# A change to a kernel

A Trainium2 kernel in raw Bass. Each change is traced through the code before it is run; then its result is given, and at the end why.

## The inputs

The reference program's inputs, by name, type and shape:

~~~text
x: float32 [64, 64, 128]
ctx_1024: float32 [64, 64, 128]
mask_Bx1x1xS2_bk0: bool [64, 1, 1, 64]
L0_xattn_Wq: float32 [128, 128]
L0_xattn_bq: float32 [128]
L0_xattn_Wk: float32 [128, 128]
L0_xattn_bk: float32 [128]
L0_xattn_Wv: float32 [128, 128]
L0_xattn_bv: float32 [128]
L0_ffn_Wr: float32 [8, 128]
L0_ffn_Wg: float32 [8, 128, 128]
L0_ffn_Wu: float32 [8, 128, 128]
L0_ffn_Wd: float32 [8, 128, 128]
L0_ffn_Sg: float32 [128, 128]
L0_ffn_Su: float32 [128, 128]
L0_ffn_Sd: float32 [128, 128]
L1_xattn_Wq: float32 [128, 128]
L1_xattn_bq: float32 [128]
L1_xattn_Wk: float32 [128, 128]
L1_xattn_bk: float32 [128]
L1_xattn_Wv: float32 [128, 128]
L1_xattn_bv: float32 [128]
L1_xattn_Wo: float32 [128, 128]
L1_xattn_bo: float32 [128]
L1_xattn_m_k: float32 [1, 64, 128]
L1_xattn_m_v: float32 [1, 64, 128]
L1_ffn_Wqkv: float32 [384, 128]
L1_ffn_bqkv: float32 [384]
L1_ffn_Wo: float32 [128, 128]
L1_ffn_bo: float32 [128]
L1_ffn_g1: float32 [128]
L1_ffn_be1: float32 [128]
L1_ffn_g2: float32 [128]
L1_ffn_be2: float32 [128]
L1_ffn_Wg: float32 [8, 128]
L1_ffn_W1: float32 [8, 128, 512]
L1_ffn_b1: float32 [8, 512]
L1_ffn_W2: float32 [8, 512, 128]
L1_ffn_b2: float32 [8, 128]
~~~

## The kernel

This version passes the check below. Parts that the changes do not touch are left out, as marked.

~~~python
from contextlib import ExitStack
import numpy as np
import concourse.bass as bass
from concourse import mybir
ALU = mybir.AluOpType
ACT = mybir.ActivationFunctionType
AX = mybir.AxisListType
F32 = mybir.dt.float32
BF16 = mybir.dt.bfloat16
U8 = mybir.dt.uint8
P = 128
S = 64
B = 64
N = B * S
T = N // P
GT = 4
GW = GT * P
G = T // GT
EPS = 1e-5
H = 16
DK = P // H
M = 64
# ... lines 23 to 28 stand in the diff
C_BQ, C_BK, C_XBQ, C_XBK, C_MBQ, C_MBK, C_HEAD = range(7)
C_HEAD4 = C_HEAD + 16
NCOLS = C_HEAD4 + 4
def wait(eng, sem, value):
    if isinstance(value, int) and value <= 0:
        return
    eng.wait_ge(sem, value)
def program(nc, x, ctxT, maskrow, wA, wB, wC, memT, mem, wF, w1, w2, b1, b2, rows, cols, out):
    with ExitStack() as ctx:
        def sb(name, shape, dt=F32):
            return ctx.enter_context(nc.sbuf_tensor(name, shape, dt))
        def sem(name):
            return ctx.enter_context(nc.semaphore(name))
        def pair(name):
            return [sem(f"{name}{i}") for i in range(2)]
        bank = ctx.enter_context(nc.psum_tensor("bank", [P, 8, 512], F32))
        X = sb("X", [P, T, P])
        wA_s = sb("wA_s", [P, 3, P])
        rows_s = sb("rows_s", [P, NROWS, P])
        cols_s = sb("cols_s", [P, NCOLS])
        ident = sb("ident", [P, P])
        neghalf = sb("neghalf", [P, GT])
        st = sb("st", [P, 2, GT, 6])
        lsum = sb("lsum", [P, 2, GT, 2])
        ldif = sb("ldif", [P, 2, GT])
        mean = sb("mean", [P, 2, GT])
        ve = sb("ve", [P, 2, GT])
        rstd = sb("rstd", [P, 2, GT])
        xn = sb("xn", [P, 2, GT, P])
        xnT = sb("xnT", [P, 2, GW])
        ctxb = sb("ctxb", [P, 2, GW])
        qT = sb("qT", [P, 2, GW])
        kT = sb("kT", [P, 2, GW])
        vS = sb("vS", [P, 2, GT, P])
        mx = sb("mx", [P, 2, GT])
        ss = sb("ss", [P, 2, GT, S])
        pbd = sb("pbd", [P, 2, GT, P])
        pT = sb("pT", [P, 2, GT, P])
        rs = sb("rs", [P, 2, GT])
        ri = sb("ri", [P, 2, GT])
        NE = E + 1
        big = sb("big", [P, E * 4 * P])
# ... lines 71 to 74 left out
        desc = sb("desc", [P, GT, E])
        le = sb("le", [P, 2, GT, E])
        r8 = [sb(f"r8{i}", [P, GT, E]) for i in range(4)]
        r1 = [sb(f"r1{i}", [P, GT]) for i in range(6)]
        comb = sb("comb", [P, 2, GT, E])
        th = sb("th", [P, 2, GW])
        ga = sb("ga", [P, 2, GW])
        hT = sb("hT", [P, 2, GW])
# ... lines 83 to 94 left out
        csub = sb("csub", [P, 2, 4, P])
# ... lines 96 to 102 left out
        x3 = nc.dram_tensor("x3", (N, P), F32, kind="Internal").ap()
        x3_t = x3.rearrange("(t p) d -> p t d", p=P)
        wF_s = sb("wF_s", [P, 4 * P + E])
        at = [0]
        def part(shape):
            n = int(np.prod(shape))
            v = arena[:, at[0]:at[0] + n]
            at[0] += n
            names = "abcd"[:len(shape)]
            return v.rearrange(f"p ({' '.join(names)}) -> p {' '.join(names)}", **dict(zip(names, shape)))
        xg = part([2, GT, P])
        dbq = sb("dbq", [P, 4])
        q4 = part([2, H4, GW])
        v4 = sb("v4", [P, 2, GT, H4 * (D4 + 1)])
        dmx = sb("dmx", [P, 2, 8])
        dsub = part([2, 8, S])
# ... lines 119 to 132 stand in the diff
        id_zero, id_ready, const_ready = sem("id_zero"), sem("id_ready"), sem("const_ready")
# ... lines 134 to 147 stand in the diff
            for part in ahead:
                part(0, 0, 0)
            def call(g, par, half, half1, last=False):
                def nxt(k):
                    if not last:
                        ahead[k](g + 1, 1 - par, half1)
                main(g, par, half, nxt)
            call(0, 0, 0, 0)
            with eng.Fori(0, (G - 2) // 2) as i:
# ... lines 157 to 205 stand in the diff
                i = nc.tensor.transpose(bank[:, 0, t * P:(t + 1) * P], xn[:, par, t, :], ident[:])
            i.then_inc(n["tr"], 1)
        block = ctx.enter_context(nc.Block())
        @block.sync
        def _(sp):
# ... lines 211 to 213 left out
            def a_load(g, par, half):
# ... lines 215 to 217 left out
                sp.dma_start(ctxb[:, par, :], ctxT[:, bass.ds(g * GW, GW)]).then_inc(a["ctx"][par], 16)
            steps(sp, [a_load], lambda g, par, half, nxt: nxt(0))
            sp.dma_start(wB_s[:], wB).then_inc(wB_in, 16)
            sp.dma_start(wC_s[:], wC.rearrange("p (i d) -> p i d", i=4)).then_inc(wC_in, 16)
# ... lines 222 to 227 stand in the diff
                sp.dma_start(ctxb[:, par, :], ctxT[:, bass.ds(g * GW, GW)]).then_inc(c["ctx"][par], 16)
            def c_store(g, par, half, nxt):
                nxt(0)
                sp.wait_ge(c["xo"], g + 1)
# ... lines 232 to 239 stand in the diff
            def rows_of(dram, g, n):
# ... lines 241 to 259 stand in the diff
        @block.gpsimd
        def _(pool):
            nc.gpsimd.memset(ident[:], 0.0).then_inc(id_zero, 1)
            pool.wait_ge(id_zero, 1)
            nc.gpsimd.affine_select(out=ident[:], in_=ident[:], compare_op=ALU.not_equal, fill=1.0, base=0,
                                    pattern=[[-1, P]], channel_multiplier=1).then_inc(id_ready, 1)
            nc.gpsimd.memset(neghalf[:], -0.5).then_inc(const_ready, 1)
            nc.gpsimd.memset(pbd[:], 0.0).then_inc(const_ready, 1)
# ... lines 268 to 273 stand in the diff
            pool.wait_ge(const_ready, 3)
            for n in (a, b, c):
                steps(pool, [lambda g, par, half: pool_rstd(pool, n, g, par)], lambda g, par, half, nxt: nxt(0))
            pool.wait_ge(c["s"], 16 * G)
            nc.gpsimd.memset(dP[:], 0.0).then_inc(d["const"], 1)
# ... lines 279 to 293 stand in the diff
                dve.wait_ge(a["x"][par], 16 * (half + 1))
                layer_norm_rows(dve, a, g, par)
# ... lines 296 to 300 left out
            def a_main(g, par, half, nxt):
                dve.wait_ge(a["s"], g + 1)
                s = bank[:, 4, 0:GT * S].rearrange("p (t k) -> p t k", t=GT)
                nc.vector.tensor_reduce(mx[:, par, :], s, AX.X, ALU.max).then_inc(a["mx"], 1)
                dve.wait_ge(a["mx"], g + 1)
                wait(dve, a["exp"], g - 1)
                nc.vector.tensor_tensor(ss[:, par], s, mx[:, par, :].unsqueeze(2).to_broadcast([P, GT, S]),
# ... lines 308 to 318 stand in the diff
                    i = nc.vector.scalar_tensor_tensor(xt, bank[:, 6, t * P:(t + 1) * P], ri[:, par, t:t + 1], xt,
                                                       ALU.mult, ALU.add)
                i.then_inc(a["xo"], 1)
# ... lines 322 to 326 left out
            def b_logits(g, par, half):
                lg = bank[:, 1, 0:GT * E].rearrange("p (t e) -> p t e", t=GT)
                dve.wait_ge(b["logit"], g + 1)
                nc.vector.tensor_reduce(r1[0][:], lg, AX.X, ALU.max).then_inc(b["lmax"], 1)
# ... lines 331 to 336 left out
                def then(i):
                    step[0] += 1
                    i.then_inc(b["route"], 1)
                    dve.wait_ge(b["route"], ROUTE * g + step[0])
# ... lines 341 to 363 left out
                nc.vector.scalar_tensor_tensor(rest, one2, 0.5, e8, ALU.mult, ALU.mult).then_inc(b["route"], 1)
                dve.wait_ge(b["route"], ROUTE * g + ROUTE)
                nc.vector.tensor_tensor(comb[:, par], rest, spread(r), ALU.mult).then_inc(b["comb"], 1)
# ... lines 367 to 376 left out
                        nc.vector.scalar_tensor_tensor(xt, o, 0.5, xt, ALU.mult, ALU.add).then_inc(b["acc"], 1)
# ... lines 378 to 421 left out
                def part(g, par, half):
                    dve.wait_ge(c["qT"], g + 1)
                    wait(dve, c["s"], 16 * (g - 1))
                    for h in range(8 * k, 8 * k + 8):
                        i = nc.vector.tensor_scalar(qx[:, par, :, h * S:(h + 1) * S],
                                                    qT[:, par, :].rearrange("p (b s) -> p b s", b=NB),
                                                    cols_s[:, C_HEAD + h:C_HEAD + h + 1], None, ALU.mult)
                    if k:
                        i.then_inc(c["qx"], 1)
                return part
            def c_value(k):
                def part(g, par, half):
                    dve.wait_ge(c["v"], 2 * g + k + 1)
                    wait(dve, c["pv"], 16 * (g - 1))
                    nb = NB // 2
                    v = v1[0:S, par, k * nb:(k + 1) * nb, :].rearrange("p b (h d) -> p b h d", h=H)
                    bias = rows_s[0:S, R_XBV, :].rearrange("p (h d) -> p h d", h=H).unsqueeze(1)
                    for n in range(nb):
                        i = nc.vector.tensor_tensor(
                            v[:, n, :, 0:DK], bank[0:S, 0, n * P:(n + 1) * P].rearrange("p (h d) -> p h d", h=H),
                            rows_s[0:S, R_XBV, :].rearrange("p (h d) -> p h d", h=H), ALU.add)
                    i.then_inc(c["vS"], 1)
# ... lines 444 to 468 left out
                    nc.vector.tensor_reduce(cmx[:, j % 2, :], s, AX.X, ALU.max).then_inc(c["mx"], 1)
# ... lines 470 to 497 left out
            def d_value(g, par, half):
                dve.wait_ge(d["v"], g + 1)
                wait(dve, d["pv"], 4 * (g - 1))
                bias = rows_s[:, R_QKVBV, :].rearrange("p (h d) -> p h d", h=H4)
                for t in range(GT):
                    i = nc.vector.tensor_tensor(
# ... lines 504 to 509 stand in the diff
                    dve.wait_ge(d["s"], 2 * g + m + 1)
                    nc.vector.tensor_reduce(dmx[:, m, :], s, AX.X, ALU.max).then_inc(d["mx"], 1)
                    dve.wait_ge(d["mx"], 2 * g + m + 1)
                    wait(dve, d["exp"], 2 * g + m - 1)
# ... lines 514 to 519 stand in the diff
                    nc.vector.reciprocal(drv[:, m].rearrange("p (h t) -> p h t", h=2), o[:, :, :, D4]).then_inc(d["rv"], 1)
                    dve.wait_ge(d["rv"], 2 * g + m + 1)
                    wait(dve, d["otr"], g)
                    for h in range(2):
                        i = nc.vector.tensor_tensor(
                            dOa[:, :, (2 * m + h) * D4:(2 * m + h + 1) * D4], o[:, h, :, 0:D4],
# ... lines 526 to 586 stand in the diff
                act.wait_ge(a["tr"], g + 1)
                wait(act, a["q"], g - 1)
                nc.scalar.copy(xnT[:, par, :], bank[:, 0, :]).then_inc(a["xnT"], 1)
                act.wait_ge(a["k"], g + 1)
                nc.scalar.activation(kT[:, par, :], bank[:, 2, :], ACT.Identity,
                                     bias=cols_s[:, C_BK:C_BK + 1]).then_inc(a["kT"], 1)
            def a_qT(g, par, half):
                act.wait_ge(a["q"], g + 1)
                nc.scalar.activation(qT[:, par, :], bank[:, 1, :], ACT.Identity,
                                     bias=cols_s[:, C_BQ:C_BQ + 1]).then_inc(a["qT"], 1)
# ... lines 597 to 683 left out
            def d_qT(g, par, half):
# ... lines 685 to 688 left out
                                             scale=cols_s[:, C_HEAD4 + h:C_HEAD4 + h + 1])
                i.then_inc(d["qT"], 1)
# ... lines 691 to 696 stand in the diff
                    wait(act, d["ptr"], 4 * (g - 1) + 2 * m + 2)
                    for n in range(2):
                        h = slice(n * S, (n + 1) * S)
# ... lines 700 to 705 stand in the diff
                    wait(act, d["pv"], w - 1)
                    nc.scalar.copy(cPT[:, h % 2, :], bank[:, 6 + h % 2, :]).then_inc(d["pT"], 1)
# ... lines 708 to 710 left out
                wait(act, d["wo"], g)
                nc.scalar.copy(cOT[:], bank[:, 2, :]).then_inc(d["oT"], 1)
                nxt(1)
            nc.scalar.activation(dbq[:], cols_s[:, C_HEAD4:C_HEAD4 + 4], ACT.Copy,
# ... lines 715 to 742 stand in the diff
                pe.wait_ge(a["xn"], g + 1)
                wait(pe, a["xnT"], g)
                transpose_xn(pe, a, g, par)
                pe.wait_ge(a["ctx"][par], 16 * (half + 1))
# ... lines 747 to 798 left out
                def down(u):
                    w, pu = NE * g + u, (par + u) % 2
                    pe.wait_ge(b["h"], w + 1)
                    wait(pe, b["acc"], w - 1)
                    for t in range(GT):
                        i = nc.tensor.matmul(bank[:, 6 + pu, t * P:(t + 1) * P], hT[:, pu, t * P:(t + 1) * P],
                                             wdown[:, u, :], start=True, stop=True)
                    i.then_inc(b["down"], 1)
# ... lines 807 to 839 left out
                def part(g, par, half):
                    pe.wait_ge(c["kT"], g + 1)
                    if k:
                        pe.wait_ge(c["vS"], 2 * g + 1)
                    for n in range(NB // 2):
                        m = (k * NB // 2 + n) * S
                        i = nc.tensor.matmul(bank[0:S, 0, n * P:(n + 1) * P], ctxb[:, par, m:m + S], wC_s[:, 2, :],
                                             start=True, stop=True)
                    i.then_inc(c["v"], 1)
# ... lines 849 to 948 left out
            def d_turn(g, par, half):
# ... lines 950 to 955 left out
                nc.tensor.matmul(bank[:, 0, :], wF_s[:, P:2 * P], xnT[:, par, :], start=True, stop=True).then_inc(d["k"], 1)
            def d_v(g, par, half):
                pe.wait_ge(d["qT"], g + 1)
                for t in range(GT):
# ... lines 960 to 965 stand in the diff
                for m in range(2):
                    for h in range(2):
                        for t in range(GT):
                            for n in range(2):
                                k = (2 * t + n) * S
                                i = nc.tensor.matmul(
# ... lines 972 to 982 stand in the diff
                                             v4[:, par, t, h * (D4 + 1):(h + 1) * (D4 + 1)], start=True, stop=True)
                    i.then_inc(d["pv"], 1)
# ... lines 985 to 1002 left out
                for t in range(GT):
                    i = nc.tensor.matmul(bank[:, 3, t * P:(t + 1) * P], cOT[:, t * P:(t + 1) * P], wF_s[:, 3 * P:4 * P],
                                         start=True, stop=True)
# ... lines 1006 to 1064 stand in the diff
    a = {k: np.asarray(v) for k, v in inputs.items()}
    cat = lambda parts: np.ascontiguousarray(np.concatenate([p.reshape(P, -1) for p in parts], axis=1))
    bqkv = a["L1_ffn_bqkv"].reshape(3, P)
    arrays = {
# ... lines 1069 to 1075 left out
        "memT": np.ascontiguousarray(a["L1_xattn_m_k"][0].T),
        "mem": np.ascontiguousarray(a["L1_xattn_m_v"][0]),
# ... lines 1078 to 1084 stand in the diff
            a["L1_ffn_be1"], a["L1_ffn_g2"], a["L1_ffn_be2"]]).reshape(1, -1), (P, NROWS * P))),
        "cols": np.ascontiguousarray(np.stack([a["L0_xattn_bq"], a["L0_xattn_bk"], a["L1_xattn_bq"],
# ... lines 1087 to 1099 left out
~~~

## The check

Each version is built for the chip and then run in the instruction-level simulator with its race detector on. The run must end, and the outputs must be finite and agree with the reference within bounds. A version can fail by a data race, a semaphore race, a deadlock, NaN or inf, wrong values, a read of memory that it has not written, or a refusal by the build. The simulator fills memory that was never written with NaN and refuses most reads of bytes that still belong to an earlier tile. The race detector takes semaphore waits and drains, with what follows from them, as order. Queue order serves between TensorE's matmuls and transposes, except in the row-tile case below; on another engine it does not order a compute instruction's write after an earlier compute instruction's read, whatever the distance. It also counts as data races, when nothing orders them, two engines on one PSUM bank and 32-partition quadrant, reads included; two matmuls from different row tiles of one tiling mode into one bank and quadrant; and two Pool instructions in which different Q7 cores both read or both write the same 16 partitions, the cores being counted from each operand's start partition. A wait on an engine's compute instruction covers its earlier compute instructions. Most reads of SBUF or PSUM bytes last written under another tensor's name are refused, padding included.

## Change 1, to the kernel above

~~~diff
--- before.py
+++ after.py
@@ -23,6 +23,7 @@
 VW = DK + 1
 NEG = -1e30
 E = 8
+NT = T + E
 WQ, WK, WV = range(3)
 R_BV, R_XBV, R_XBO, R_QKVBV, R_BO, R_G1, R_BE1, R_G2, R_BE2 = range(9)
 NROWS = 9
@@ -119,14 +120,37 @@
         dP = part([16, P])
         drv = sb("drv", [P, 2, 8])
         dOa = sb("dOa", [P, GT, P])
-        z = sb("z", [P, GT, P])
+        z = ss[:].rearrange("p i t k -> p (i t k)").rearrange("p (t d) -> p t d", t=GT)
         ys = xg
-        mT = sb("mT", [P, GW])
-        b1_s = sb("b1_s", [P, 4 * E])
-        b2_s = sb("b2_s", [P, P])
+        yT = ga[:, 1, :]
+        mall = sb("mall", [P, T, E])
+        xs = nc.dram_tensor("xs", (NT * P, P), F32, kind="Internal").ap()
+        os = nc.dram_tensor("os", (NT * P, P), F32, kind="Internal").ap()
+        b1_s = part([E * 4 * P])
+        b2_s = hT[:].rearrange("p i w -> p (i w)")
+        before = sb("before", [P, P])
+        ones = sb("ones", [P, 2 * P])
+        zero = sb("zero", [P, P])
+        starts_i = sb("starts_i", [P, T], mybir.dt.int32)
+        starts = sb("starts", [P, T])
+        tiles_i = sb("tiles_i", [P, NT], mybir.dt.int32)
+        tiles = sb("tiles", [P, NT])
+        flat = csub[:].rearrange("p i u k -> p (i u k)")
+        cum, cumx, pos = [flat[:, i * E * T:(i + 1) * E * T].rearrange("p (e t) -> p e t", e=E) for i in range(3)]
+        big8 = th[:, 0, 0:NT * E].rearrange("p (j e) -> p j e", e=E)
+        n8 = [sb(f"n8{i}", [P, E]) for i in range(5)]
+        slotf = sb("slotf", [P, T])
+        slot = sb("slot", [P, T], mybir.dt.uint32)
+        tef = sb("tef", [P, NT])
+        te = sb("te", [P, NT], mybir.dt.int32)
+        xe = [xn[:, i, 0, :] for i in range(2)]
+        xeT = [xnT[:, i, 0:P] for i in range(2)]
+        he = [q4[:, i, 0, :] for i in range(2)]
+        heT = [q4[:, i, 1, :] for i in range(2)]
+        oe = [xn[:, i, 1, :] for i in range(2)]
         w1_s = big
         w2_s = part([E * 4 * P])
-        h4 = q4
+        og = big[:].rearrange("p (t d) -> p t d", t=T)
         yo = vS
         xr = pbd
         w_in = sem("w_in")
@@ -134,14 +158,20 @@
         def sems(prefix, names, **more):
             return {n: sem(f"{prefix}_{n}") for n in names.split()} | more
         wB_in, wC_in = sem("wB_in"), sem("wC_in")
-        LN = "bn ln rstd xn tr xnT "
-        a = sems("a", LN + "q k v qT kT vS s mx sub exp sum ri ptr pT o xo", x=pair("a_x"), ctx=pair("a_ctx"))
-        b = sems("b", LN + "logit lmax lsub lexp route comb gate up tanh act h down acc")
+        stats, scales = sem("stats"), sem("scales")
+        LN = "xn tr xnT "
+        a = sems("a", LN + "q k v qT kT vS s mx sub exp ri ptr pT o xo", ln=stats, rstd=scales, past=0,
+                 x=pair("a_x"), ctx=pair("a_ctx"))
+        b = sems("b", LN + "logit lmax lsub lexp route comb gate up tanh act h down acc", ln=stats, rstd=scales, past=G)
         c = sems("c", LN + "q k v mask qT kT vS s mx sub exp ptr pT pv oc bt rv on otr oT wo xa xo const memrow qx",
-                 ctx=pair("c_ctx"))
-        d = sems("d", LN + "q k v qT kT vS s mx sub exp ptr pT pv rv on otr oT wo z zb lg normed const bq", x=pair("d_x"))
-        dn = sems("dn", LN)
-        e = sems("e", LN + "ys logit route mtr mT bias yb up h down acc lg normed y", out=pair("e_out"), x=pair("e_x"))
+                 ln=stats, rstd=scales, past=2 * G, ctx=pair("c_ctx"))
+        d = sems("d", "ln rstd xnT q k v qT kT vS s mx sub exp ptr pT pv rv on otr oT wo z lg normed const bq ytr yT logit route ycopy",
+                 past=0, x=pair("d_x"))
+        dn = sems("dn", "ln rstd xn tr", past=0)
+        m = sems("m", "tr xT h hb htr hT up o", x=pair("m_x"), out=pair("m_out"))
+        r_step, r_sums, slots_ready = sem("r_step"), sem("r_sums"), sem("slots_ready")
+        xs_zero, xs_in, io_ready = sem("xs_zero"), sem("xs_in"), sem("io_ready")
+        e = sems("e", "add lg normed y", ln=stats, rstd=scales, past=3 * G, x=pair("e_x"), out=pair("e_out"), rows=pair("e_rows"))
         x3_out, wF_in = sem("x3_out"), sem("wF_in")
         x_t = x.rearrange("(t p) d -> p t d", p=P)
         def steps(eng, ahead, main):
@@ -157,49 +187,51 @@
                 call(2 * i + 1, 1, i, i + 1)
                 call(2 * i + 2, 0, i + 1, i + 1)
             call(G - 1, 1, (G - 1) // 2, None, last=True)
-        def layer_norm_stats(dve, done, g, par):
+        def tile_steps(eng, step):
+            for j in range(2):
+                step(j, j, 0, NT - j)
+            with eng.Fori(1, NT // 2 - 1) as i:
+                for j in range(2):
+                    step(2 * i + j, j, i, 3)
+            for j in range(NT - 2, NT):
+                step(j, j % 2, j // 2, NT - j)
+        def layer_norm_stats(dve, n, g, par, src):
+            def then(i, k):
+                i.then_inc(n["ln"], 1)
+                dve.wait_ge(n["ln"], 5 * (g + n["past"]) + k)
+            for t in range(GT):
+                i = nc.vector.bn_stats(st[:, par, t, :], src(t))
+            then(i, 1)
             even, odd = st[:, par, :, 1:3], st[:, par, :, 4:6]
             nc.vector.tensor_tensor(lsum[:, par], even, odd, ALU.add)
-            nc.vector.tensor_tensor(ldif[:, par], even[:, :, 0], odd[:, :, 0], ALU.subtract).then_inc(done, 1)
-            dve.wait_ge(done, 4 * g + 1)
+            then(nc.vector.tensor_tensor(ldif[:, par], even[:, :, 0], odd[:, :, 0], ALU.subtract), 2)
             nc.vector.tensor_scalar(mean[:, par], lsum[:, par, :, 0], 0.5, None, ALU.mult)
-            nc.vector.tensor_tensor(ldif[:, par], ldif[:, par], ldif[:, par], ALU.mult).then_inc(done, 1)
-            dve.wait_ge(done, 4 * g + 2)
-            nc.vector.scalar_tensor_tensor(ve[:, par], ldif[:, par], P / 4.0, lsum[:, par, :, 1],
-                                           ALU.mult, ALU.add).then_inc(done, 1)
-            dve.wait_ge(done, 4 * g + 3)
-            nc.vector.tensor_scalar(ve[:, par], ve[:, par], 1.0 / P, EPS, ALU.mult, ALU.add).then_inc(done, 1)
+            then(nc.vector.tensor_tensor(ldif[:, par], ldif[:, par], ldif[:, par], ALU.mult), 3)
+            then(nc.vector.scalar_tensor_tensor(ve[:, par], ldif[:, par], P / 4.0, lsum[:, par, :, 1],
+                                                ALU.mult, ALU.add), 4)
+            nc.vector.tensor_scalar(ve[:, par], ve[:, par], 1.0 / P, EPS, ALU.mult, ALU.add).then_inc(n["ln"], 1)
+            dve.wait_ge(n["rstd"], g + n["past"] + 1)
         def layer_norm_rows(dve, n, g, par, src=lambda g, t: X[:, g * GT + t, :]):
-            for t in range(GT):
-                i = nc.vector.bn_stats(st[:, par, t, :], src(g, t))
-            i.then_inc(n["bn"], 1)
-            dve.wait_ge(n["bn"], g + 1)
-            layer_norm_stats(dve, n["ln"], g, par)
-            dve.wait_ge(n["rstd"], g + 1)
+            layer_norm_stats(dve, n, g, par, lambda t: src(g, t))
             wait(dve, n["tr"], g - 1)
             for t in range(GT):
                 i = nc.vector.tensor_scalar(xn[:, par, t, :], src(g, t), mean[:, par, t:t + 1],
                                             rstd[:, par, t:t + 1], ALU.subtract, ALU.mult)
             i.then_inc(n["xn"], 1)
         def layer_norm_affine(dve, n, g, par, src, out_rows, r_gain, r_bias):
-            for t in range(GT):
-                i = nc.vector.bn_stats(st[:, par, t, :], src(t))
-            i.then_inc(n["bn"], 1)
-            dve.wait_ge(n["bn"], g + 1)
-            layer_norm_stats(dve, n["ln"], g, par)
-            dve.wait_ge(n["rstd"], g + 1)
+            layer_norm_stats(dve, n, g, par, src)
             for t in range(GT):
                 i = nc.vector.tensor_scalar(xn[:, par, t, :], src(t), mean[:, par, t:t + 1],
                                             rstd[:, par, t:t + 1], ALU.subtract, ALU.mult)
-            i.then_inc(n["xn"], 1)
-            dve.wait_ge(n["xn"], g + 1)
+            i.then_inc(n["lg"], 1)
+            dve.wait_ge(n["lg"], 2 * g + 1)
             nc.vector.tensor_tensor(xn[:, par], xn[:, par], rows_s[:, r_gain:r_gain + 1, :].to_broadcast([P, GT, P]),
                                     ALU.mult).then_inc(n["lg"], 1)
-            dve.wait_ge(n["lg"], g + 1)
+            dve.wait_ge(n["lg"], 2 * g + 2)
             nc.vector.tensor_tensor(out_rows, xn[:, par], rows_s[:, r_bias:r_bias + 1, :].to_broadcast([P, GT, P]),
                                     ALU.add).then_inc(n["normed"], 1)
         def pool_rstd(pool, n, g, par):
-            pool.wait_ge(n["ln"], 4 * (g + 1))
+            pool.wait_ge(n["ln"], 5 * (g + n["past"] + 1))
             nc.gpsimd.tensor_tensor(rstd[:, par, :], ve[:, par, :], neghalf[:], ALU.pow).then_inc(n["rstd"], 1)
         def transpose_xn(pe, n, g, par):
             for t in range(GT):
@@ -222,6 +254,9 @@
             sp.dma_start(memT_s[:], memT).then_inc(wC_in, 16)
             sp.dma_start(mem_s[M:P, :], mem).then_inc(wC_in, 16)
             sp.dma_start(maskb[:], bass.AP(maskrow.tensor, 0, [[0, P], [1, N]])).then_inc(wC_in, 16)
+            sp.wait_ge(const_ready, 3)
+            sp.dma_start(xs.rearrange("(j p) d -> p j d", p=P),
+                         zero[:].unsqueeze(1).to_broadcast([P, NT, P])).then_inc(xs_zero, 16)
             sp.wait_ge(a["o"], G)
             def c_load(g, par, half):
                 wait(sp, c["v"], 2 * g - 2)
@@ -232,8 +267,8 @@
                 sp.dma_start(x3_t[:, bass.ds(g * GT, GT), :], X[:, bass.ds(g * GT, GT), :]).then_inc(x3_out, 16)
             steps(sp, [c_load], c_store)
             sp.dma_start(wF_s[:], wF).then_inc(wF_in, 16)
-            sp.dma_start(b1_s[:], b1).then_inc(wF_in, 16)
-            sp.dma_start(b2_s[0:E, :], b2).then_inc(wF_in, 16)
+            sp.dma_start(b1_s, bass.AP(b1.tensor, 0, [[0, P], [1, 4 * E * P]])).then_inc(wF_in, 16)
+            sp.dma_start(b2_s, bass.AP(b2.tensor, 0, [[0, P], [1, E * P]])).then_inc(wF_in, 16)
             sp.dma_start(w1_s[:], w1).then_inc(wF_in, 16)
             sp.dma_start(w2_s[:], w2).then_inc(wF_in, 16)
             sp.wait_ge(x3_out, 16 * G)
@@ -241,19 +276,34 @@
                 return dram.rearrange("(b g t n) d -> n b g t d", b=B, g=G, n=2)[n][:, bass.ds(g, 1)].rearrange(
                     "b g t d -> b (g t) d")
             def d_load(g, par, half):
-                wait(sp, d["z"], g - 1)
+                wait(sp, d["ytr"], g - 1)
+                wait(sp, d["ycopy"], g - 1)
                 for n in range(2):
                     sp.dma_start(xg[n * S:(n + 1) * S, par], rows_of(x3, g, n)).then_inc(d["x"][par], 16)
             steps(sp, [d_load], lambda g, par, half, nxt: nxt(0))
+            def m_load(j, par, half):
+                wait(sp, m["tr"], j - 1)
+                sp.dma_start(xe[par], xs[bass.ds(j * P, P), :]).then_inc(m["x"][par], 16)
+            def m_store(j, par, half):
+                sp.wait_ge(m["o"], j + 1)
+                sp.dma_start(os[bass.ds(j * P, P), :], oe[par]).then_inc(m["out"][par], 16)
+            def m_step(j, par, half, left):
+                if left > 2:
+                    m_load(j + 2, par, half + 1)
+                m_store(j, par, half)
+            sp.wait_ge(xs_in, 16 * T)
+            m_load(0, 0, 0)
+            m_load(1, 1, 0)
+            tile_steps(sp, m_step)
+            def e_load(g, par, half):
+                wait(sp, e["y"], g - 1)
+                for n in range(2):
+                    sp.dma_start(xr[n * S:(n + 1) * S, par], rows_of(x3, g, n)).then_inc(e["x"][par], 16)
             def e_store(g, par, half, nxt):
                 nxt(0)
                 sp.wait_ge(e["y"], g + 1)
                 for n in range(2):
                     sp.dma_start(rows_of(out, g, n), yo[n * S:(n + 1) * S, par]).then_inc(e["out"][par], 16)
-            def e_load(g, par, half):
-                wait(sp, e["y"], g - 1)
-                for n in range(2):
-                    sp.dma_start(xr[n * S:(n + 1) * S, par], rows_of(x3, g, n)).then_inc(e["x"][par], 16)
             steps(sp, [e_load], e_store)
             for par in range(2):
                 sp.wait_ge(e["out"][par], 16 * G)
@@ -268,6 +318,16 @@
             for k in range(E):
                 i = nc.gpsimd.memset(desc[:, :, k:k + 1], float(E - k))
             i.then_inc(const_ready, 1)
+            nc.gpsimd.memset(zero[:], 0.0)
+            nc.gpsimd.memset(ones[:], 1.0).then_inc(io_ready, 1)
+            pool.wait_ge(io_ready, 1)
+            nc.gpsimd.affine_select(out=before[:], in_=ones[:, 0:P], compare_op=ALU.is_gt, fill=0.0, base=0,
+                                    pattern=[[1, P]], channel_multiplier=-1)
+            nc.gpsimd.iota(starts_i[:], pattern=[[P, T]], base=0, channel_multiplier=0)
+            nc.gpsimd.iota(tiles_i[:], pattern=[[1, NT]], base=0, channel_multiplier=0).then_inc(io_ready, 1)
+            pool.wait_ge(io_ready, 2)
+            nc.gpsimd.tensor_copy(starts[:], starts_i[:])
+            nc.gpsimd.tensor_copy(tiles[:], tiles_i[:]).then_inc(io_ready, 1)
             nc.gpsimd.memset(onesb[:], 1.0)
             nc.gpsimd.memset(v1[:], 1.0).then_inc(c["const"], 1)
             nc.gpsimd.memset(v4[:], 1.0).then_inc(d["const"], 1)
@@ -279,15 +339,27 @@
             def d_rstd(g, par, half, nxt):
                 nxt(0)
                 pool_rstd(pool, d, g, par)
+                pool.wait_ge(d["normed"], g + 1)
+                nc.gpsimd.tensor_copy(X[:, bass.ds(g * GT, GT), :], ys[:, par]).then_inc(d["ycopy"], 1)
             steps(pool, [lambda g, par, half: pool_rstd(pool, dn, g, par)], d_rstd)
-            def e_copy(g, par, half):
-                pool.wait_ge(d["normed"], g + 1)
-                wait(pool, e["tr"], g - 1)
-                nc.gpsimd.tensor_copy(ys[:, par], X[:, bass.ds(g * GT, GT), :]).then_inc(e["ys"], 1)
-            def e_rstd(g, par, half, nxt):
-                nxt(0)
-                pool_rstd(pool, e, g, par)
-            steps(pool, [e_copy], e_rstd)
+            pool.wait_ge(slots_ready, 1)
+            pool.wait_ge(xs_zero, 16)
+            pool.wait_ge(d["ycopy"], G)
+            for t in range(T):
+                pool.indirect_dma_start(xs, bass.IndirectOffsetOnAxis(ap=slot[:, t:t + 1], axis=0),
+                                        X[:, t, :], None).then_inc(xs_in, 16)
+            for par in range(2):
+                pool.wait_ge(m["out"][par], 16 * (NT // 2))
+            for g in range(G):
+                if g >= 2:
+                    pool.wait_ge(e["rows"][g % 2], 16 * GT * (g // 2))
+                for t in range(g * GT, (g + 1) * GT):
+                    pool.indirect_dma_start(og[:, t, :], None, os,
+                                            bass.IndirectOffsetOnAxis(ap=slot[:, t:t + 1], axis=0)
+                                            ).then_inc(e["rows"][g % 2], 16)
+                if g:
+                    pool_rstd(pool, e, g - 1, (g - 1) % 2)
+            pool_rstd(pool, e, G - 1, 1)
         @block.vector
         def _(dve):
             def a_norm(g, par, half):
@@ -308,11 +380,11 @@
                                         ALU.subtract).then_inc(a["sub"], 1)
                 nxt(0)
                 dve.wait_ge(a["exp"], g + 1)
-                nc.vector.tensor_reduce(rs[:, par, :], pbd[:, par], AX.X, ALU.add).then_inc(a["sum"], 1)
-                dve.wait_ge(a["sum"], g + 1)
+                nc.vector.tensor_reduce(rs[:, par, :], pbd[:, par], AX.X, ALU.add).then_inc(a["ri"], 1)
+                dve.wait_ge(a["ri"], 2 * g + 1)
                 nc.vector.reciprocal(ri[:, par, :], rs[:, par, :]).then_inc(a["ri"], 1)
                 nxt(1)
-                dve.wait_ge(a["ri"], g + 1)
+                dve.wait_ge(a["ri"], 2 * g + 2)
                 dve.wait_ge(a["o"], g + 1)
                 for t in range(GT):
                     xt = X[:, g * GT + t, :]
@@ -504,6 +576,22 @@
                         v4[:, par, t, :].rearrange("p (h d) -> p h d", h=H4)[:, :, 0:D4],
                         bank[:, 1, t * P:(t + 1) * P].rearrange("p (h d) -> p h d", h=H4), bias, ALU.add)
                 i.then_inc(d["vS"], 1)
+            def d_route(g):
+                lg = bank[:, 3, 0:GT * E].rearrange("p (t e) -> p t e", t=GT)
+                key = r8[0][:]
+                dve.wait_ge(d["logit"], g + 1)
+                nc.vector.tensor_reduce(r1[0][:], lg, AX.X, ALU.max).then_inc(d["route"], 1)
+                dve.wait_ge(d["route"], 5 * g + 1)
+                nc.vector.tensor_tensor(key, lg, r1[0][:].unsqueeze(2).to_broadcast([P, GT, E]),
+                                        ALU.is_equal).then_inc(d["route"], 1)
+                dve.wait_ge(d["route"], 5 * g + 2)
+                nc.vector.tensor_tensor(key, key, desc[:], ALU.mult).then_inc(d["route"], 1)
+                dve.wait_ge(d["route"], 5 * g + 3)
+                nc.vector.tensor_reduce(r1[1][:], key, AX.X, ALU.max).then_inc(d["route"], 1)
+                dve.wait_ge(d["route"], 5 * g + 4)
+                nc.vector.tensor_tensor(mall[:, bass.ds(g * GT, GT), :], key,
+                                        r1[1][:].unsqueeze(2).to_broadcast([P, GT, E]),
+                                        ALU.is_equal).then_inc(d["route"], 1)
             def d_main(g, par, half, nxt):
                 for m in range(2):
                     s = bank[:, 4 + m, :].rearrange("p (u k) -> p u k", k=S)
@@ -514,6 +602,8 @@
                     nc.vector.tensor_tensor(dsub[:, m], s, dmx[:, m, :].unsqueeze(2).to_broadcast([P, 8, S]),
                                             ALU.subtract).then_inc(d["sub"], 1)
                 nxt(0)
+                if not (isinstance(g, int) and g == 0):
+                    d_route(g - 1)
                 for m in range(2):
                     o = bank[:, 2 + m, 0:8 * (D4 + 1)].rearrange("p (h t d) -> p h t d", h=2, t=GT)
                     dve.wait_ge(d["pv"], 4 * g + 2 * m + 2)
@@ -526,61 +616,76 @@
                             drv[:, m, h * GT:(h + 1) * GT].unsqueeze(2).to_broadcast([P, GT, D4]), ALU.mult)
                     i.then_inc(d["on"], 1)
                 dve.wait_ge(d["wo"], g + 1)
-                nc.vector.tensor_tensor(z[:], xn[:, par], bank[:, 3, :].rearrange("p (t d) -> p t d", t=GT),
+                nc.vector.tensor_tensor(z, xn[:, par], bank[:, 3, :].rearrange("p (t d) -> p t d", t=GT),
                                         ALU.add).then_inc(d["z"], 1)
-                dve.wait_ge(d["z"], g + 1)
-                nc.vector.tensor_tensor(z[:], z[:], rows_s[:, R_BO:R_BO + 1, :].to_broadcast([P, GT, P]),
-                                        ALU.add).then_inc(d["zb"], 1)
-                dve.wait_ge(d["zb"], g + 1)
-                layer_norm_affine(dve, d, g, par, lambda t: z[:, t, :], X[:, bass.ds(g * GT, GT), :], R_G1, R_BE1)
+                dve.wait_ge(d["z"], 2 * g + 1)
+                nc.vector.tensor_tensor(z, z, rows_s[:, R_BO:R_BO + 1, :].to_broadcast([P, GT, P]),
+                                        ALU.add).then_inc(d["z"], 1)
+                dve.wait_ge(d["z"], 2 * g + 2)
+                layer_norm_affine(dve, d, g, par, lambda t: z[:, t, :], ys[:, par], R_G1, R_BE1)
                 nxt(1)
             steps(dve, [d_norm, d_value], d_main)
-            def e_logits(g, par, half):
-                lg = bank[:, 1, 0:GT * E].rearrange("p (t e) -> p t e", t=GT)
-                key = r8[0][:]
-                dve.wait_ge(e["logit"], g + 1)
-                wait(dve, e["acc"], E * (g - 1))
-                nc.vector.tensor_reduce(r1[0][:], lg, AX.X, ALU.max).then_inc(e["route"], 1)
-                dve.wait_ge(e["route"], 5 * g + 1)
-                nc.vector.tensor_tensor(key, lg, r1[0][:].unsqueeze(2).to_broadcast([P, GT, E]),
-                                        ALU.is_equal).then_inc(e["route"], 1)
-                dve.wait_ge(e["route"], 5 * g + 2)
-                nc.vector.tensor_tensor(key, key, desc[:], ALU.mult).then_inc(e["route"], 1)
-                dve.wait_ge(e["route"], 5 * g + 3)
-                nc.vector.tensor_reduce(r1[1][:], key, AX.X, ALU.max).then_inc(e["route"], 1)
-                dve.wait_ge(e["route"], 5 * g + 4)
-                nc.vector.tensor_tensor(le[:, par], key, r1[1][:].unsqueeze(2).to_broadcast([P, GT, E]),
-                                        ALU.is_equal).then_inc(e["route"], 1)
-            def e_bias(g, par, half):
-                y = X[:, bass.ds(g * GT, GT), :]
-                dve.wait_ge(e["bias"], g + 1)
-                dve.wait_ge(e["ys"], g + 1)
-                nc.vector.tensor_tensor(y, y, bank[:, 7, :].rearrange("p (t d) -> p t d", t=GT),
-                                        ALU.add).then_inc(e["yb"], 1)
+            d_route(G - 1)
+            count = [0]
+            def then(i):
+                count[0] += 1
+                i.then_inc(r_step, 1)
+                dve.wait_ge(r_step, count[0])
+            rank = bank[:, 0, 0:E * T].rearrange("p (e t) -> p e t", e=E)
+            total = bank[:, 1, 0:E * T]
+            has = mall[:].rearrange("p t e -> p e t")
+            n_e, used, upto, adjust, n_tmp = [v[:] for v in n8]
+            dve.wait_ge(r_sums, 2)
+            dve.wait_ge(io_ready, 3)
+            then(nc.vector.tensor_tensor_scan(cum[:].rearrange("p e t -> p (e t)"), ones[:, 0:E * T], total, 0.0,
+                                              ALU.mult, ALU.add))
+            then(nc.vector.tensor_tensor(cumx[:], cum[:], total.rearrange("p (e t) -> p e t", e=E), ALU.subtract))
+            then(nc.vector.tensor_tensor(n_e, cum[:, :, T - 1], cumx[:, :, 0], ALU.subtract))
+            then(nc.vector.tensor_tensor(pos[:], n_e.unsqueeze(2).to_broadcast([P, E, T]),
+                                         starts[:].unsqueeze(1).to_broadcast([P, E, T]), ALU.is_gt))
+            then(nc.vector.tensor_reduce(used, pos[:], AX.X, ALU.add))
+            then(nc.vector.tensor_tensor_scan(upto, ones[:, 0:E], used, 0.0, ALU.mult, ALU.add))
+            then(nc.vector.tensor_tensor(n_tmp, upto, used, ALU.subtract))
+            nc.vector.tensor_tensor(big8[:], upto.unsqueeze(1).to_broadcast([P, NT, E]),
+                                    tiles[:].unsqueeze(2).to_broadcast([P, NT, E]), ALU.is_le)
+            then(nc.vector.scalar_tensor_tensor(adjust, n_tmp, float(P), cumx[:, :, 0], ALU.mult, ALU.subtract))
+            nc.vector.tensor_reduce(tef[:], big8[:], AX.X, ALU.add)
+            then(nc.vector.tensor_tensor(pos[:], rank, cumx[:], ALU.add))
+            then(nc.vector.tensor_tensor(pos[:], pos[:], adjust.unsqueeze(2).to_broadcast([P, E, T]), ALU.add))
+            nc.vector.tensor_scalar(te[:], tef[:], float(E - 1), None, ALU.min)
+            then(nc.vector.tensor_tensor(pos[:], pos[:], has, ALU.mult))
+            then(nc.vector.tensor_reduce(slotf[:], pos[:].rearrange("p e t -> p t e"), AX.X, ALU.add))
+            nc.vector.tensor_copy(slot[:], slotf[:]).then_inc(slots_ready, 1)
+            dve.wait_ge(slots_ready, 1)
+            def m_hidden(j, par):
+                expert = dve.value_load(te[0:1, bass.ds(j, 1)], min_val=0, max_val=E - 1)
+                dve.wait_ge(m["h"], j + 1)
+                wait(dve, m["htr"], j - 1)
+                nc.vector.tensor_tensor(he[par], bank[:, 1 + par, :], b1_s[:, bass.ds(expert * 4 * P, 4 * P)],
+                                        ALU.add).then_inc(m["hb"], 1)
+            def m_output(j, par, half):
+                expert = dve.value_load(te[0:1, bass.ds(j, 1)], min_val=0, max_val=E - 1)
+                dve.wait_ge(m["up"], j + 1)
+                wait(dve, m["out"][par], 16 * half)
+                nc.vector.tensor_tensor(oe[par], bank[:, 5 + par, 0:P], b2_s[:, bass.ds(expert * P, P)],
+                                        ALU.add).then_inc(m["o"], 1)
+            def m_step(j, par, half, left):
+                if left > 1:
+                    m_hidden(j + 1, 1 - par)
+                m_output(j, par, half)
+            m_hidden(0, 0)
+            tile_steps(dve, m_step)
             def e_main(g, par, half, nxt):
-                for u in range(E):
-                    w = E * g + u
-                    if u == 0:
-                        dve.wait_ge(e["yb"], g + 1)
-                    dve.wait_ge(e["down"], w + 1)
-                    wait(dve, e["acc"], w)
-                    for t in range(GT):
-                        xt = X[:, g * GT + t, :]
-                        i = nc.vector.scalar_tensor_tensor(z[:, t, :] if u == E - 1 else xt,
-                                                           bank[:, 4 + u % 2, t * P:(t + 1) * P],
-                                                           le[:, par, t, u:u + 1], xt, ALU.mult, ALU.add)
-                    i.then_inc(e["acc"], 1)
-                    if u == 2:
-                        nxt(0)
-                    if u == 3:
-                        nxt(1)
-                dve.wait_ge(e["acc"], E * g + E)
-                wait(dve, e["out"][par], 32 * half)
+                dve.wait_ge(e["rows"][par], 16 * GT * (half + 1))
+                nc.vector.tensor_tensor(z, og[:, bass.ds(g * GT, GT), :], X[:, bass.ds(g * GT, GT), :],
+                                        ALU.add).then_inc(e["add"], 1)
+                dve.wait_ge(e["add"], g + 1)
                 layer_norm_affine(dve, e, g, par, lambda t: z[:, t, :], xn[:, par], R_G2, R_BE2)
                 dve.wait_ge(e["normed"], g + 1)
                 dve.wait_ge(e["x"][par], 32 * (half + 1))
+                wait(dve, e["out"][par], 32 * half)
                 nc.vector.tensor_tensor(yo[:, par], xn[:, par], xr[:, par], ALU.add).then_inc(e["y"], 1)
-            steps(dve, [e_logits, e_bias], e_main)
+            steps(dve, [], e_main)
         @block.scalar
         def _(act):
             def a_xT(g, par, half):
@@ -691,6 +796,10 @@
                 act.wait_ge(d["k"], g + 1)
                 nc.scalar.activation(kT[:, par, :], bank[:, 0, :], ACT.Identity,
                                      bias=cols_s[:, C_MBK:C_MBK + 1]).then_inc(d["kT"], 1)
+            def d_yT(g):
+                act.wait_ge(d["ytr"], g + 1)
+                wait(act, d["logit"], g)
+                nc.scalar.copy(yT, bank[:, 3, :]).then_inc(d["yT"], 1)
             def d_main(g, par, half, nxt):
                 for m in range(2):
                     act.wait_ge(d["sub"], 2 * g + m + 1)
@@ -700,6 +809,8 @@
                         i = nc.scalar.activation(dP[h, 8 * m:8 * m + 8, n * S:(n + 1) * S], dsub[h, m], ACT.Exp,
                                                  scale=D4 ** -0.5)
                     i.then_inc(d["exp"], 1)
+                if not (isinstance(g, int) and g == 0):
+                    d_yT(g - 1)
                 for h in range(H4):
                     w = 4 * g + h
                     act.wait_ge(d["ptr"], w + 1)
@@ -715,28 +826,20 @@
                                  scale=cols_s[:, C_MBQ:C_MBQ + 1]).then_inc(d["bq"], 1)
             act.wait_ge(d["bq"], 1)
             steps(act, [d_xT, d_qT], d_main)
-            def e_xT(g, par, half):
-                act.wait_ge(e["tr"], g + 1)
-                wait(act, e["up"], 4 * E * (g - 1))
-                nc.scalar.copy(xnT[:, par, :], bank[:, 0, :]).then_inc(e["xnT"], 1)
-            def e_mT(g, par, half):
-                act.wait_ge(e["mtr"], g + 1)
-                wait(act, e["bias"], g)
-                nc.scalar.copy(mT[0:E, :], bank[0:E, 0, :]).then_inc(e["mT"], 1)
-            def e_main(g, par, half, nxt):
-                for u in range(E):
-                    for k in range(4):
-                        w = 4 * (E * g + u) + k
-                        act.wait_ge(e["up"], w + 1)
-                        if k == 0:
-                            wait(act, e["down"], E * g + u - 1)
-                        nc.scalar.activation(h4[:, u % 2, k, :], bank[:, 2 + k % 2, :], ACT.Relu,
-                                             bias=b1_s[:, 4 * u + k:4 * u + k + 1]).then_inc(e["h"], 1)
-                    if u == 1:
-                        nxt(0)
-                    if u == 3:
-                        nxt(1)
-            steps(act, [e_xT, e_mT], e_main)
+            d_yT(G - 1)
+            def m_xT(j, par):
+                act.wait_ge(m["tr"], j + 1)
+                wait(act, m["h"], j - 1)
+                nc.scalar.copy(xeT[par], bank[:, 0, 0:P]).then_inc(m["xT"], 1)
+            def m_step(j, par, half, left):
+                act.wait_ge(m["htr"], j + 1)
+                wait(act, m["up"], j - 1)
+                nc.scalar.activation(heT[par], bank[:, 3 + par, :], ACT.Relu).then_inc(m["hT"], 1)
+                if left > 2:
+                    m_xT(j + 2, par)
+            m_xT(0, 0)
+            m_xT(1, 1)
+            tile_steps(act, m_step)
         @block.tensor
         def _(pe):
             def a_kv(g, par, half):
@@ -960,6 +1063,16 @@
                     i = nc.tensor.matmul(bank[:, 1, t * P:(t + 1) * P], xnT[:, par, t * P:(t + 1) * P],
                                          wF_s[:, 2 * P:3 * P], start=True, stop=True)
                 i.then_inc(d["v"], 1)
+            def d_router(g, par):
+                pe.wait_ge(d["normed"], g + 1)
+                for t in range(GT):
+                    i = nc.tensor.transpose(bank[:, 3, t * P:(t + 1) * P], ys[:, par, t, :], ident[:])
+                i.then_inc(d["ytr"], 1)
+                pe.wait_ge(d["yT"], g + 1)
+                for t in range(GT):
+                    i = nc.tensor.matmul(bank[:, 3, t * E:(t + 1) * E], yT[:, t * P:(t + 1) * P], wF_s[:, 4 * P:],
+                                         start=True, stop=True)
+                i.then_inc(d["logit"], 1)
             def d_main(g, par, half, nxt):
                 pe.wait_ge(d["kT"], g + 1)
                 wait(pe, d["sub"], 2 * g)
@@ -972,11 +1085,15 @@
                                     bank[n * S:(n + 1) * S, 4 + m, (h * GT + t) * S:(h * GT + t + 1) * S],
                                     q4[:, par, 2 * m + h, k:k + S], kT[:, par, k:k + S], start=True, stop=True)
                     i.then_inc(d["s"], 1)
+                if not (isinstance(g, int) and g == 0):
+                    d_router(g - 1, 1 - par)
                 def pv(h):
                     w = 4 * g + h
                     pe.wait_ge(d["pT"], w + 1)
                     pe.wait_ge(d["vS"], g + 1)
-                    wait(pe, d["z"], g)
+                    wait(pe, d["z"], 2 * g - 1)
+                    if h >= 2:
+                        wait(pe, d["route"], 5 * g - 4)
                     for t in range(GT):
                         k = (h % 2 * GT + t) * (D4 + 1)
                         i = nc.tensor.matmul(bank[:, 2 + h // 2, k:k + D4 + 1], cPT[:, h % 2, t * P:(t + 1) * P],
@@ -1006,59 +1123,45 @@
                 i.then_inc(d["wo"], 1)
                 nxt(1)
             steps(pe, [d_turn, d_v], d_main)
-            pe.wait_ge(d["z"], G)
-            def e_turn(g, par, half):
-                pe.wait_ge(e["ys"], g + 1)
-                wait(pe, e["mT"], g)
-                for t in range(GT):
-                    i = nc.tensor.transpose(bank[:, 0, t * P:(t + 1) * P], ys[:, par, t, :], ident[:])
-                i.then_inc(e["tr"], 1)
-            def e_router(g, par, half):
-                pe.wait_ge(e["xnT"], g + 1)
-                wait(pe, e["route"], 5 * g)
-                for t in range(GT):
-                    i = nc.tensor.matmul(bank[:, 1, t * E:(t + 1) * E], xnT[:, par, t * P:(t + 1) * P],
-                                         wF_s[:, 4 * P:], start=True, stop=True)
-                i.then_inc(e["logit"], 1)
-            def e_bias(g, par, half):
-                pe.wait_ge(e["route"], 5 * (g + 1))
-                for t in range(GT):
-                    i = nc.tensor.transpose(bank[0:E, 0, t * P:(t + 1) * P], le[:, par, t, :], ident[:])
-                i.then_inc(e["mtr"], 1)
-                pe.wait_ge(e["mT"], g + 1)
-                wait(pe, e["yb"], g)
-                for t in range(GT):
-                    i = nc.tensor.matmul(bank[:, 7, t * P:(t + 1) * P], mT[0:E, t * P:(t + 1) * P], b2_s[0:E, :],
-                                         start=True, stop=True)
-                i.then_inc(e["bias"], 1)
-            def e_main(g, par, half, nxt):
-                def down(u):
-                    w = E * g + u
-                    pe.wait_ge(e["h"], 4 * (w + 1))
-                    wait(pe, e["acc"], w - 1)
-                    for t in range(GT):
-                        for k in range(4):
-                            i = nc.tensor.matmul(bank[:, 4 + u % 2, t * P:(t + 1) * P],
-                                                 h4[:, u % 2, k, t * P:(t + 1) * P],
-                                                 w2_s[:, (4 * u + k) * P:(4 * u + k + 1) * P],
-                                                 start=(k == 0), stop=(k == 3))
-                    i.then_inc(e["down"], 1)
-                for u in range(E):
-                    for k in range(4):
-                        w = 4 * (E * g + u) + k
-                        wait(pe, e["h"], w - 1)
-                        nc.tensor.matmul(bank[:, 2 + k % 2, :], w1_s[:, (4 * u + k) * P:(4 * u + k + 1) * P],
-                                         xnT[:, par, :], start=True, stop=True).then_inc(e["up"], 1)
-                    if u:
-                        down(u - 1)
-                    if u == 1:
-                        nxt(0)
-                    if u == 2:
-                        nxt(1)
-                    if u == 3:
-                        nxt(2)
-                down(E - 1)
-            steps(pe, [e_turn, e_router, e_bias], e_main)
+            d_router(G - 1, 1)
+            pe.wait_ge(d["route"], 5 * G)
+            pe.wait_ge(io_ready, 3)
+            has = mall[:].rearrange("p t e -> p e t")
+            for n, w in enumerate((before[:], ones[:, 0:P])):
+                nc.tensor.matmul(bank[:, n, 0:E * T], w, has, start=True, stop=True).then_inc(r_sums, 1)
+            pe.wait_ge(slots_ready, 1)
+            def m_turn(j, par, half):
+                pe.wait_ge(m["x"][par], 16 * (half + 1))
+                wait(pe, m["xT"], j)
+                nc.tensor.transpose(bank[:, 0, 0:P], xe[par], ident[:]).then_inc(m["tr"], 1)
+            def m_up(j, par):
+                expert = pe.value_load(te[0:1, bass.ds(j, 1)], min_val=0, max_val=E - 1)
+                pe.wait_ge(m["xT"], j + 1)
+                wait(pe, m["hb"], j - 1)
+                nc.tensor.matmul(bank[:, 1 + par, :], xeT[par], w1_s[:, bass.ds(expert * 4 * P, 4 * P)],
+                                 start=True, stop=True).then_inc(m["h"], 1)
+            def m_step(j, par, half, left):
+                pe.wait_ge(m["hb"], j + 1)
+                wait(pe, m["hT"], j - 1)
+                for k in range(4):
+                    i = nc.tensor.transpose(bank[:, 3 + par, k * P:(k + 1) * P], he[par][:, k * P:(k + 1) * P],
+                                            ident[:])
+                i.then_inc(m["htr"], 1)
+                if left > 1:
+                    m_up(j + 1, 1 - par)
+                if left > 2:
+                    m_turn(j + 2, par, half + 1)
+                expert = pe.value_load(te[0:1, bass.ds(j, 1)], min_val=0, max_val=E - 1)
+                pe.wait_ge(m["hT"], j + 1)
+                wait(pe, m["o"], j - 1)
+                for k in range(4):
+                    i = nc.tensor.matmul(bank[:, 5 + par, 0:P], heT[par][:, k * P:(k + 1) * P],
+                                         w2_s[:, bass.ds((expert * 4 + k) * P, P)], start=(k == 0), stop=(k == 3))
+                i.then_inc(m["up"], 1)
+            m_turn(0, 0, 0)
+            m_turn(1, 1, 0)
+            m_up(0, 0)
+            tile_steps(pe, m_step)
 def kernel(**inputs):
     import concourse.bacc as bacc
     from concourse.bass_utils import run_bass_kernel_spmd
@@ -1078,7 +1181,7 @@
         "wF": cat([a["L1_ffn_Wqkv"].T, a["L1_ffn_Wo"].T, a["L1_ffn_Wg"].T]),
         "w1": cat([a["L1_ffn_W1"].transpose(1, 0, 2)]),
         "w2": cat([a["L1_ffn_W2"].reshape(E, 4, P, P).transpose(2, 0, 1, 3)]),
-        "b1": np.ascontiguousarray(a["L1_ffn_b1"].reshape(4 * E, P).T),
+        "b1": np.ascontiguousarray(a["L1_ffn_b1"]),
         "b2": np.ascontiguousarray(a["L1_ffn_b2"]),
         "rows": np.ascontiguousarray(np.broadcast_to(np.stack([
             a["L0_xattn_bv"], a["L1_xattn_bv"], a["L1_xattn_bo"], bqkv[2], a["L1_ffn_bo"], a["L1_ffn_g1"],
~~~

### Trace

1. Diff order.
 - Constants: NT = T + E = 40.
 - Buffers: z aliases ss; yT = ga[:,1]; b1_s is a new arena part; b2_s aliases hT. New tensors mall, before, ones, zero, starts, tiles, n8, slot, te. cum/cumx/pos lie in csub, big8 in th. xe/oe lie in xn, xeT in xnT, he/heT in q4, og in big. DRAM xs and os are new.
 - Semaphores: stats and scales are shared by a, b, c, e through `past`; d and dn keep their own; m, slots_ready, xs_in and others are new.
 - layer_norm: 5 increments per group. `tile_steps` is new.
 - SP: zero fill of xs, broadcast b1/b2, d_load waits, m_load/m_store, e_load.
 - Pool: zero, ones, before, iota, ycopy, scatter, gather.
 - DVE: a["ri"] doubled, d_route, z counts doubled, slot arithmetic, m_hidden/m_output, e_main.
 - ACT: d_yT in bank 3, m_xT, ReLU.
 - PE: d_router in bank 3, pv waits on z and route, rank sums in banks 0 and 1, the m matmuls.
 - Host: b1 layout.

2. Sizes. z needs 4·128 = 512 floats and ss holds 2·4·64 = 512. b2_s needs 1024 and hT holds 2·512. csub holds 1024 and the three slices take 768. big8 takes 40·8 = 320 of 512. og takes 32·128 = 4096 of big's 4096. The arena parts from xg onward now sum to 1024+4096+1024+2048+4096+4096 = 16384 floats. The arena's declaration is left out, so the fit cannot be formed.

3. Shared layer-norm counters, G = 8. Phase a ends stats at 40, and b's group 0 waits 5·8+1 = 41. Pool waits 5·(0+8+1) = 45, which is the fifth increment, and DVE waits scales 9. Phase c starts at 80, e at 120. All stats increments come from DVE in order. mean is written before the awaited third increment and is read after the rstd wait. The counts fit.

4. Does the SP fill read `zero` before it is written? SP waits const_ready 3, but `memset(zero[:], 0.0)` stands after the third increment. That wait alone does not cover it. Before this point SP ran all of a_load, whose reuse waits are in the omitted lines 215-217. A wait there on phase-a work of a later group would depend on pool_rstd, which is after the memset on Pool. The deciding line is not printed, so nothing is claimed.

5. d buffers. ys = xg. d_load(g+1) waits `d["ytr"]` and `d["ycopy"]` at g, so both consumers of the same-parity group g-1 are done. ys[par] is written after DVE's own reads of xg through several lg waits. Is there a cycle? DVE d_norm(g+1) needs that load, so ytr of g-1. PE issues it in d_main(g) after the s matmuls, needing only normed g, already reached. ycopy of g-1 comes from the Pool turn before. No cycle shows.

6. Bank 3 in d_main(g), g = 1. DVE's z of group 0 reads bank 3 and `normed` reaches 1. PE d_router(0) waits it, transposes into bank 3 and increments ytr. ACT copies to yT, PE waits yT 1 and writes logits at bank 3, columns 0:32. DVE d_route(0) waits logit 1. These handovers are ordered.

7. When does bank 3 become free for pv(2)? d_route(g-1) counts from 5(g-1). The first instruction, `tensor_reduce(r1[0][:], lg, ...)`, raises route to 5g-4. DVE waits that value, then runs `tensor_tensor(key, lg, r1[0]..., ALU.is_equal)`, which also reads lg in bank 3, and it raises route to 5g-3. Only then is the bank free.

8. PE's pv has `if h >= 2: wait(pe, d["route"], 5 * g - 4)` and then writes `bank[:, 2 + h // 2, k:k + D4 + 1]`, bank 3 for h = 2. With g = 1 the wait is route ≥ 1, met by the reduce. The is_equal of group 0 makes it 2 and is not covered. For middle g = 4 the wait is 16 and the second read finishes at 17. For g = 7 it is 31 against 32.

9. Does another wait order it? `d["pT"]` w+1 comes from ACT after ptr; ACT waited sub (DVE before nxt(0) and before d_route) and d_yT waits ytr and logit, both PE increments. `d["vS"]` g+1 is from d_value(g), an earlier DVE item. z ≥ 2g-1 is from the previous d_main. DVE's rv and on of group g follow d_route, but otr transposes dOa, which takes columns of both m, so a wait on both `on` increments belongs after pv(3). If d_turn(g+1) comes first, its dn["xn"] dependency precedes d_route on DVE. No printed line reaches the second read.

10. The consequence. DVE reads columns 0:32 of bank 3 on all partitions, and the matmul for h = 2, t = 0 starts at k = 0. Those are the same bytes as well as the same bank and quadrants. The PSUM page of the Trainium skill says a TensorE write and a VectorE read of one bank × quadrant must be kept apart by semaphores, by bank.

11. Remaining places. tile_steps: 0 and 1, then i = 1..18 gives 2..37, then 38 and 39, so the last load is j+2 = 39. Bank 0: m_turn waits xT j. Banks 1/2: m_up waits hb j-1. Banks 3/4: transposes wait hT j-1. Banks 5/6: matmuls wait o j-1. oe waits out 16·half. PE and DVE read te after slots_ready, whose increment follows te's write. Scatter waits slots_ready, xs_zero and ycopy 8. Gathers wait both m["out"] pairs at 320, so every w1_s read is over before og is written. e rows: 64 per group, and the next same-parity batch waits the former's full count. The rank matmuls wait route 40, so mall is whole.

12. Weighing. The certain fault is the wait one increment short in pv(2), present from g = 1, before the m and e phases. An ordering detector should report it even where timing keeps the accesses apart. Omitted arena size and SP waits are lesser risks. The forecast is a data race on PSUM bank 3 between DVE's is_equal read and PE's pv write.

Verdict before the run: it fails with a data race (chance of passing: 12 in 100).

### Result

The version failed with a data race.

~~~text
PsumBankConflict: PSUM bank conflict (core 0): PE WRITE(bank) and the earlier DVE READ(bank) both use PSUM bank 3, partitions 0-31, and nothing orders them: the earlier instruction is DVE instruction #1615 and engine PE is only synchronized with DVE instructions through #1614.
Prior Instruction I-2977 : DVE TensorTensor wait:S[d_route]>=R[DVE_tmp_2974] out=[dt.float32@r80_set:[[32, 128], [1, 32]]] in=[dt.float32@bank_set+1536:[[4096, 128], [1, 32]], dt.float32@r10_set:[[4, 128], [1, 4], [0, 8]]] op=AluOpType.is_equal  update:S[d_route]++1
Current Instruction I-7790 :  PE Matmult wait:S[d_route]>=R[PE_tmp_7787] out=[dt.float32@bank_set+1536:[[4096, 128], [1, 33]]] in=[dt.float32@v4_set+594:[[1056, 128], [1, 33]], dt.float32@cPT_set:[[1024, 128], [1, 128]]] start_tensor_calc=True stop_tensor_calc=True tile_size=(128, 128) tile_position=(0, 0) 
~~~

## Trying a fix

Steps 7 and 8 of the trace hold: DVE #1615 is the `is_equal` read of bank 3 in `d_route`, writing `r80`, and PE is synchronized only through #1614, the `tensor_reduce`. The repair must make `pv` wait one increment later, at 5g-3.

~~~diff
--- before.py
+++ after.py
@@ -1094,5 +1094,5 @@
                     wait(pe, d["z"], 2 * g - 1)
                     if h >= 2:
-                        wait(pe, d["route"], 5 * g - 4)
+                        wait(pe, d["route"], 5 * g - 3)
                     for t in range(GT):
                         k = (h % 2 * GT + t) * (D4 + 1)
~~~

The second increment of `d_route(g-1)` brings the count to 5g-3 and is carried by the last reader of the logits, so PE's write to bank 3 follows both reads. At g = 0 the value is -3 and no wait is emitted. `is_equal` needs only the earlier reduce, so no deadlock arises, and DVE itself waits this count before its next increment. The remaining risk is a later fault in the slot, scatter or expert phases, which this run never reached; their printed counts agree. Chance of passing: 82 in 100.

The patched version passed the check.

The run confirms that 5g-3 orders PE's bank 3 writes after both logit reads and that no further fault shows in the check; the patched version was not run on a chip. The patch cures the fault. It gives up only the overlap of pv(2) with the `is_equal`, which was the race itself, and keeps the whole change. The printed code shows no other place to mend.

## Why change 1 failed

The rule that decides the case is the one in the Trainium skill's PSUM page: guard by bank × quadrant, so a writer has to be ordered after the last read of the bank, not after the first.

Before the change, no router work used bank 3 in phase d. The router ran in phase e with its logits in bank 1, and PE's next logits waited `5 * g`, a whole routine. In phase d, the `z` add was the last read of bank 3 in a group, and pv's wait on `d["z"]` covered it.

By that page, an overlap on the chip raises `PSUM_COLLISION` and spoils the read; the write also covers the logits' own columns. Whether the timing makes them overlap on a chip is not run.

The trace in hindsight. The forecast was right, by the right cause. Steps 7 and 8 decided it: their counts of the two reads against the wait recount at g = 1, 4 and 7. Step 10's columns 0:32 match the read in the message.

Step 9 partly guessed where the `otr` wait stands, since those lines are left out; the message confirms that no other order reached the read. Steps 2 and 4 left the arena's size and the read of `zero` open. The patched version, which differs from the failing one only in this wait, passed, so the check found no fault in either.

To carry over. When a reused PSUM bank is released by a semaphore that counts several steps of one routine, find the last step that reads the quadrants of the bank which the writer will use. Then check that the writer waits for that step's count or a later one, or is ordered after that step by another wait. The first reader's count is not enough.
